# Expert slot pipeline: loop start, steady-state waits, and the point where row ids are kept

A Trainium2 kernel in raw Bass, reviewed for correctness before it was run.

## The reference

~~~python
import numpy as np
import jax
import jax.numpy as jnp
def _softmax(x, axis=-1):
    return jax.nn.softmax(x, axis=axis)
def _gelu(x):
    return jax.nn.gelu(x, approximate=True)
def _silu(x):
    return jax.nn.silu(x)
def _sigmoid(x):
    return jax.nn.sigmoid(x)
def _layernorm(x, axis=-1, eps=1e-05):
    m = jnp.mean(x, axis=axis, keepdims=True)
    v = jnp.var(x, axis=axis, keepdims=True)
    return (x - m) / jnp.sqrt(v + eps)
def _scatter_add(tgt, idx, src, axis=0):
    return tgt.at[idx].add(src)
def _segment_sum(src, seg, n):
    return jax.ops.segment_sum(src, seg, n)
kernel_name = 'mk_macaron_d1_jaxref_r8_f65872'
def setup_inputs(seed: int=0):
    np.random.seed(seed)
    _w = jnp.asarray
    def _L0_attn_setup():
        import jax, jax.numpy as jnp
        import numpy as np
        HEADS = 8
        DIM_HEAD = 128
        ATTN_MATRIX_SCALE = 1.5
        SCALE = DIM_HEAD ** (-0.5)
        def _split_heads(t):
            b, n, _ = t.shape
            t = t.reshape(b, n, HEADS, DIM_HEAD)
            return t.transpose(2, 0, 1, 3).reshape(HEADS, b * n, DIM_HEAD)
        key = jax.random.key(seed)
        ks = jax.random.split(key, 7)
        b, n, m = (2, 256, 256)
        qd, cd, inner = (128, 96, HEADS * DIM_HEAD)
        x = jax.random.normal(ks[0], (b, n, qd), dtype=jnp.float32)
        context = jax.random.normal(ks[1], (b, m, cd), dtype=jnp.float32)
        Wq = jax.random.normal(ks[2], (qd, inner), dtype=jnp.float32) * qd ** (-0.5)
        Wk = jax.random.normal(ks[3], (cd, inner), dtype=jnp.float32) * cd ** (-0.5)
        Wv = jax.random.normal(ks[4], (cd, inner), dtype=jnp.float32) * cd ** (-0.5)
        Wout = jax.random.normal(ks[5], (inner, qd), dtype=jnp.float32) * inner ** (-0.5)
        bout = jnp.zeros((qd,), dtype=jnp.float32)
        return {'x': x, 'context': context, 'Wq': Wq, 'Wk': Wk, 'Wv': Wv, 'Wout': Wout, 'bout': bout}
    _L0_attn_in = _L0_attn_setup()
    def _L0_ffn_setup():
        import jax, jax.numpy as jnp
        import numpy as np
        D_MODEL = 128
        D_FF = 512
        NUM_EXPERTS = 8
        key = jax.random.key(seed)
        ks = jax.random.split(key, 8)
        scale_in = 1.0 / np.sqrt(D_MODEL)
        scale_ff = 1.0 / np.sqrt(D_FF)
        x = jax.random.normal(ks[0], (4, 256, D_MODEL), dtype=jnp.float32)
        gate_w = jax.random.uniform(ks[1], (NUM_EXPERTS, D_MODEL), jnp.float32, -scale_in, scale_in)
        gate_b = jax.random.uniform(ks[2], (NUM_EXPERTS,), jnp.float32, -scale_in, scale_in)
        expert_bias = jnp.zeros((NUM_EXPERTS,), dtype=jnp.float32)
        w1 = jax.random.uniform(ks[3], (NUM_EXPERTS, D_MODEL, D_FF), jnp.float32, -scale_in, scale_in)
        b1 = jax.random.uniform(ks[4], (NUM_EXPERTS, D_FF), jnp.float32, -scale_in, scale_in)
        w2 = jax.random.uniform(ks[5], (NUM_EXPERTS, D_FF, D_MODEL), jnp.float32, -scale_ff, scale_ff)
        b2 = jax.random.uniform(ks[6], (NUM_EXPERTS, D_MODEL), jnp.float32, -scale_ff, scale_ff)
        return {'x': x, 'gate_w': gate_w, 'gate_b': gate_b, 'expert_bias': expert_bias, 'w1': w1, 'b1': b1, 'w2': w2, 'b2': b2}
    _L0_ffn_in = _L0_ffn_setup()
    _d = {'L0_attn_x': _L0_attn_in['x'], 'L0_attn_context': _L0_attn_in['context'], 'L0_attn_Wq': _L0_attn_in['Wq'], 'L0_attn_Wk': _L0_attn_in['Wk'], 'L0_attn_Wv': _L0_attn_in['Wv'], 'L0_attn_Wout': _L0_attn_in['Wout'], 'L0_attn_bout': _L0_attn_in['bout'], 'L0_ffn_gate_w': _L0_ffn_in['gate_w'], 'L0_ffn_gate_b': _L0_ffn_in['gate_b'], 'L0_ffn_expert_bias': _L0_ffn_in['expert_bias'], 'L0_ffn_w1': _L0_ffn_in['w1'], 'L0_ffn_b1': _L0_ffn_in['b1'], 'L0_ffn_w2': _L0_ffn_in['w2'], 'L0_ffn_b2': _L0_ffn_in['b2']}
    _x0 = _d['L0_attn_x']
    _d['L0_attn_x'] = jax.random.normal(jax.random.fold_in(jax.random.key(seed), 1), (16, 256, 128), dtype=_x0.dtype)
    del _x0
    return _d
def reference(L0_attn_x, L0_attn_context, L0_attn_Wq, L0_attn_Wk, L0_attn_Wv, L0_attn_Wout, L0_attn_bout, L0_ffn_gate_w, L0_ffn_gate_b, L0_ffn_expert_bias, L0_ffn_w1, L0_ffn_b1, L0_ffn_w2, L0_ffn_b2):
    def _L0_attn_ref(x, context, Wq, Wk, Wv, Wout, bout):
        import jax, jax.numpy as jnp
        import numpy as np
        HEADS = 8
        DIM_HEAD = 128
        ATTN_MATRIX_SCALE = 1.5
        SCALE = DIM_HEAD ** (-0.5)
        def _split_heads(t):
            b, n, _ = t.shape
            t = t.reshape(b, n, HEADS, DIM_HEAD)
            return t.transpose(2, 0, 1, 3).reshape(HEADS, b * n, DIM_HEAD)
        b, n, _ = x.shape
        qh = _split_heads(jnp.einsum('bnq,qi->bni', x, Wq))
        kh = _split_heads(jnp.einsum('bmc,ci->bmi', context, Wk))
        vh = _split_heads(jnp.einsum('bmc,ci->bmi', context, Wv))
        sim = jnp.einsum('hid,hjd->hij', qh, kh) * SCALE
        mean = jnp.mean(sim, axis=-1, keepdims=True)
        sim = (sim - mean) * ATTN_MATRIX_SCALE + mean
        attn = jax.nn.softmax(sim, axis=-1)
        out = jnp.einsum('hij,hjd->hid', attn, vh)
        out = out.reshape(HEADS, b, n, DIM_HEAD).transpose(1, 2, 0, 3)
        out = out.reshape(b, n, HEADS * DIM_HEAD)
        return jnp.einsum('bni,iq->bnq', out, Wout) + bout
    def _L0_ffn_ref(x, gate_w, gate_b, expert_bias, w1, b1, w2, b2):
        import jax, jax.numpy as jnp
        import numpy as np
        D_MODEL = 128
        D_FF = 512
        NUM_EXPERTS = 8
        gate_logits = jnp.einsum('bsd,ed->bse', x, gate_w) + gate_b + expert_bias
        top_idx = jnp.argmax(gate_logits, axis=-1)
        out = jnp.zeros_like(x)
        for e in range(NUM_EXPERTS):
            mask = (top_idx == e)[..., None].astype(x.dtype)
            h = jax.nn.relu(jnp.einsum('bsd,df->bsf', x, w1[e]) + b1[e])
            y = jnp.einsum('bsf,fd->bsd', h, w2[e]) + b2[e]
            out = out + mask * y
        return out
    x = L0_attn_x
    x = x + 0.5 * _L0_ffn_ref(_layernorm(x, axis=-1), L0_ffn_gate_w, L0_ffn_gate_b, L0_ffn_expert_bias, L0_ffn_w1, L0_ffn_b1, L0_ffn_w2, L0_ffn_b2)
    x = x + _L0_attn_ref(_layernorm(x, axis=-1), L0_attn_context, L0_attn_Wq, L0_attn_Wk, L0_attn_Wv, L0_attn_Wout, L0_attn_bout)
    x = x + 0.5 * _L0_ffn_ref(_layernorm(x, axis=-1), L0_ffn_gate_w, L0_ffn_gate_b, L0_ffn_expert_bias, L0_ffn_w1, L0_ffn_b1, L0_ffn_w2, L0_ffn_b2)
    return x
_drawn_inputs = setup_inputs
def setup_inputs(seed=0):
    import zlib
    import numpy as np
    out = dict(_drawn_inputs(seed))
    spreads = {'L0_attn_bout': (0.0, 0.1), 'L0_ffn_expert_bias': (0.0, 0.1)}
    factors = {}
    for name, (base, spread) in spreads.items():
        noise = np.random.default_rng([zlib.crc32(name.encode()), seed]).standard_normal(out[name].shape)
        drawn = base * np.exp(spread * noise) if base else spread * noise
        out[name] = jnp.asarray(drawn.astype(out[name].dtype))
    for name, factor in factors.items():
        out[name] = (out[name] * factor).astype(out[name].dtype)
    return out
~~~

## The kernel before

This version passed the check below.

Parts that the change does not touch are left out, as marked.

~~~python
import concourse.bass as bass
from concourse import mybir
from contextlib import ExitStack
P = 128
EPS = 1e-05
def macaron_kernel(nc, x, context, Wq, Wk, Wv, Wout, bout, gate_w, gate_b, expert_bias, w1, b1, w2, b2, out):
    fp32, f32r, i32, bf16 = (mybir.dt.float32, mybir.dt.float32r, mybir.dt.int32, mybir.dt.bfloat16)
    ALU = mybir.AluOpType
    ACT = mybir.ActivationFunctionType
    AX = mybir.AxisListType
    ds = bass.ds
    N = x.shape[0] * x.shape[1]
    D = x.shape[2]
    T = N // P
    KEYS = context.shape[0] * context.shape[1]
    KC = KEYS // P
    C = context.shape[2]
    H = Wq.shape[1] // D
    SCALE = float(D) ** -0.5
    SHARPEN = 1.5
    E, F = w1.shape[0], w1.shape[2]
    FC = F // P
    SLOTS = T + E - 1
    G = 4
    NG = T // G
    ROW = D + 3
    ID, SHIFT, RSTD = D, D + 1, D + 2
    x_rows = x.rearrange("b n d -> (b n) d").rearrange("(p t) d -> p t d", t=T)
    out_rows = out.rearrange("b n d -> (b n) d")
    x1 = nc.dram_tensor("x1", [N, D], fp32, kind="Internal").ap()
    slots = [nc.dram_tensor(f"slots{r}", [SLOTS * P, ROW], fp32, kind="Internal").ap() for r in range(2)]
# ... lines 32 to 34 left out
    with ctx:
        def sb(name, shape, dt, where=ctx):
            return where.enter_context(nc.sbuf_tensor(name, shape, dt))
        def sem(name):
            return ctx.enter_context(nc.semaphore(name))
        ROWS = sb("rows", [P, T, ROW], fp32)
# ... lines 41 to 43 left out
        MH = sb("m_hi", [P, H, KEYS], f32r)
        ML = sb("m_lo", [P, H, KEYS], f32r)
        VWH = sb("vw_hi", [P, H, KC, D], f32r)
        VWL = sb("vw_lo", [P, H, KC, D], f32r)
        XN = [sb(f"xn{k}", [P, G, D], fp32) for k in range(2)]
        XNT = sb("xnT", [P, G * P], fp32)
        IDN = sb("ident", [P, P], fp32)
        BEFORE = sb("before", [P, P], bf16)
        ONES = sb("ones", [P, P], bf16)
        FILL = sb("fill", [P, ROW], fp32)
        NHALF = sb("nhalf", [P, G], fp32)
        GWR = sb("gate_w", [E, D], fp32)
        GWT = sb("gate_wT", [P, E], fp32)
        GB = sb("gate_b", [P, E], fp32)
        EB = sb("expert_bias", [P, E], fp32)
        BO = sb("bout", [P, 1], fp32)
        PREF = sb("pref", [P, E], fp32)
        TIDX = sb("tile_index", [P, SLOTS], fp32)
        BN = [sb(f"bn{k}", [P, G, 6], fp32) for k in range(2)]
        MV = [sb(f"mean_var{k}", [P, G, 2], fp32) for k in range(2)]
        VE = [sb(f"var_eps{k}", [P, G], fp32) for k in range(2)]
        RS = [sb(f"rstd{k}", [P, G], fp32) for k in range(2)]
        SH = [sb(f"shift{k}", [P, G], fp32) for k in range(2)]
        LG = sb("logits", [P, T, E], fp32)
        MX = sb("row_max", [P, T], fp32)
        OH = sb("onehot", [P, E, T], bf16)
        POS = sb("pos", [P, T], i32)
        CNT = sb("counts", [P, 6, E], fp32)
        CNTI = sb("counts_int", [P, 2, E], i32)
        ET = sb("expert_of_tile", [P, SLOTS], i32)
        ETF = sb("expert_of_tile_f", [P, SLOTS], fp32)
        SEL = sb("sel", [P, SLOTS, E - 1], fp32)
        WRK = sb("route_work", [P, E, T], fp32)
        ONF = sb("ones_f", [P, 1], fp32)
        with ExitStack() as prep:
            WRAW = sb("w_raw", [P, E * F], fp32, prep)
            CTX = sb("ctx", [P, KC, C], fp32, prep)
            CTXT = sb("ctxT", [C, KEYS], fp32, prep)
            WQR = sb("wq", [P, H, D], fp32, prep)
            WKR = sb("wk", [C, H, D], fp32, prep)
            WVR = sb("wv", [C, H, D], fp32, prep)
            WOR = sb("wout", [P, H, D], fp32, prep)
            WQT = sb("wqT", [P, P], fp32, prep)
            KT = sb("kT", [P, KEYS], fp32, prep)
            VT = sb("vT", [P, KEYS], fp32, prep)
            MT = sb("m_tmp", [P, KEYS], fp32, prep)
            SM = sb("m_sum", [P, 2], fp32, prep)
        with ExitStack() as ffn:
            B1 = sb("b1", [P, E, F], fp32, ffn)
            B2 = sb("b2", [P, E, D], fp32, ffn)
            NX = 6
            XS = sb("slot_rows", [P, NX, ROW], fp32, ffn)
            RES = sb("result_rows", [P, NX, D], fp32, ffn)
            IDS = sb("result_ids", [P, NX], i32, ffn)
            XSN = sb("slot_xn", [P, 2, D], fp32, ffn)
            XTH = sb("slot_xT_hi", [P, 2, P], f32r, ffn)
            XTL = sb("slot_xT_lo", [P, 2, P], f32r, ffn)
            HB = sb("h", [P, 3, F], fp32, ffn)
            HTH = sb("hT_hi", [P, 2, FC * P], f32r, ffn)
            HTL = sb("hT_lo", [P, 2, FC * P], f32r, ffn)
            XB = sb("x_b2", [P, 2, D], fp32, ffn)
            XB2 = sb("x_b2_y", [P, 2, D], fp32, ffn)
            YT = sb("y_lo_half", [P, 2, D], fp32, ffn)
        with ExitStack() as att:
            PTH = sb("probsT_hi", [P, 2, KC, G * P], f32r, att)
            PTL = sb("probsT_lo", [P, 2, KC, G * P], f32r, att)
            PR = sb("probs", [P, 4, KEYS], fp32, att)
            AXH = sb("xT_hi", [P, 2, G * P], f32r, att)
            AXL = sb("xT_lo", [P, 2, G * P], f32r, att)
            OT = sb("oT", [P, G * P], fp32, att)
            NM = sb("neg_max", [P, 4], fp32, att)
            SU = sb("row_sum", [P, 4], fp32, att)
            RI = sb("row_inv", [P, 4], fp32, att)
        BK = [ctx.enter_context(nc.psum_tensor(f"bank{i}", [P, 512], fp32)) for i in range(8)]
# ... lines 118 to 144 left out
        bias_half = [sem(f"bias_half{r}") for r in range(2)]
        slot_in = [[sem(f"slot_in{r}_{k}") for k in range(NX)] for r in range(2)]
        slot_out = [[sem(f"slot_out{r}_{k}") for k in range(NX)] for r in range(2)]
        s_xn, s_xT, s_xhi, s_xlo, s_h, s_hb, s_hT, s_hhi, s_hlo, s_y, s_xb, s_yb, s_fin, s_ids, s_x2 = (
            [sem(f"{n}{r}") for r in range(2)] for n in
            ("slot_xn_ready", "slot_xT_ps", "slot_xT_hi_ready", "slot_xT_lo_ready", "h_ps", "h_ready", "hT_ps",
             "hT_hi_ready", "hT_lo_ready", "y_ps", "y_hi_added", "y_lo_half", "slot_done", "ids_kept", "x_b2_ready"))
        x1_in = [sem("x1_first"), sem("x1_rest")]
        xT_hi, xT_lo = sem("xT_hi_ready"), sem("xT_lo_ready")
        scores, neg_max, probs, row_inv, normed = (sem("scores"), sem("neg_max_ready"), sem("probs_ready"),
                                                   sem("row_inv_ready"), sem("probs_normed"))
        pT_ps, pT_hi, pT_lo, av = sem("probsT_ps"), sem("probsT_hi_ready"), sem("probsT_lo_ready"), sem("av_done")
        o_kept, oT_ps, x2_ready = sem("o_kept"), sem("oT_ps"), sem("x2_ready")
        block = ctx.enter_context(nc.Block())
        HG = H * G
        BODY = 2 * HG
        UNITS = NG * HG
        LAG_T, LAG_AV = 2, 7
        def looped(it):
            return not isinstance(it, int)
        def rounds(eng, slot):
            for n in range(BODY + LAG_AV):
                slot(n, 0)
            with eng.Fori(1, NG // 2) as it:
                for n in range(LAG_AV, BODY + LAG_AV):
                    slot(n, it)
        def at_step(n, it, s, back=0):
            return [n // HG] if n % HG == s and (n // HG >= back or looped(it)) else []
        def group_tile(g, it):
            return (G * g + 2 * G * it) % T if looped(it) else G * g
        GATE, ATT = 0, 1
        def shifted(g, it, k=2):
            return g + k * it if looped(it) else g
        def tiles(eng, step, lags):
            full = (SLOTS - NX) // NX
            for m in range(NX):
                step(m, 0)
            with eng.Fori(0, full) as it:
                for m in range(NX, 2 * NX):
                    step(m, it)
            for m in range(NX * (full + 1), SLOTS + lags):
                step(m, 0)
        def live(m, lag):
            return 0 <= m - lag < SLOTS
        def tile_ap(ap2, m, it):
            return ap2[:, ds(m + NX * it, 1), :] if not isinstance(it, int) else ap2[:, m:m + 1, :]
        def expert(eng, j, it):
            at = ET[0:1, j:j + 1] if isinstance(it, int) else ET[0:1, ds(j + NX * it, 1)]
            return eng.value_load(at, min_val=0, max_val=E - 1)
        def apart(eng, passed):
            eng.sem_inc(passed, 1)
        @block.sync
        def _(sp):
            sp.dma_start(ROWS[:, :, 0:D], x_rows).then_inc(x_in, 16)
            sp.dma_start(GWR[:, :], gate_w).then_inc(small_in, 16)
            sp.dma_start(GB[:, :], gate_b.partition_broadcast(P)).then_inc(small_in, 16)
            sp.dma_start(EB[:, :], expert_bias.partition_broadcast(P)).then_inc(small_in, 16)
            sp.dma_start(BO[:, :], bout.rearrange("(d a) -> d a", a=1)).then_inc(small_in, 16)
            sp.dma_start(WRAW[:, :].rearrange("p (e f) -> p e f", e=E),
                         w1.rearrange("e d f -> d e f")).then_inc(w1_in, 16)
            sp.dma_start(CTX[:, :, :], context.rearrange("b m c -> (b m) c").rearrange("(k p) c -> p k c", p=P))\
                .then_inc(attw_in, 16)
            sp.dma_start(WQR[:, :, :], Wq.rearrange("d (h q) -> d h q", h=H)).then_inc(attw_in, 16)
            sp.dma_start(WKR[:, :, :], Wk.rearrange("c (h q) -> c h q", h=H)).then_inc(attw_in, 16)
            sp.dma_start(WVR[:, :, :], Wv.rearrange("c (h q) -> c h q", h=H)).then_inc(attw_in, 16)
            sp.dma_start(WOR[:, :, :], Wout.rearrange("(h p) q -> p h q", h=H)).then_inc(attw_in, 16)
            sp.wait_ge(w_lo, 1)
            for e in range(E):
                sp.dma_start(WRAW[:, e * F:(e + 1) * F].rearrange("p (c d) -> p c d", c=FC),
                             w2[e].rearrange("(c p) d -> p c d", p=P)).then_inc(w2_in, 16)
            def experts(r):
                if r == 0:
                    sp.wait_ge(w_lo, 2)
                    sp.wait_ge(m_lo, H)
                    sp.wait_ge(vw_lo, H)
                    sp.wait_ge(prep_v, H)
                else:
                    sp.wait_ge(av, UNITS)
                    sp.wait_ge(logits_kept, 2 * NG)
                sp.dma_start(B1[:, :, :], b1.partition_broadcast(P)).then_inc(bias_in[r], 16)
                sp.dma_start(B2[:, :, :], b2.partition_broadcast(P)).then_inc(bias_in[r], 16)
                sp.wait_ge(sorted_rows[r], 16 * T)
                slot_tiles = slots[r].rearrange("(j p) w -> p j w", p=P)
                def load(m, it):
                    if not live(m, 0):
                        return
                    if m >= NX:
                        sp.wait_ge(s_x2[r], m - NX + 1 + NX * it)
                        sp.wait_ge(s_ids[r], m - NX + 1 + NX * it)
                    sp.dma_start(XS[:, m % NX:m % NX + 1, :], tile_ap(slot_tiles, m, it))\
                        .then_inc(slot_in[r][m % NX], 16)
                tiles(sp, load, 0)
            experts(0)
            for k in range(NX):
                sp.wait_ge(slot_out[0][k], 16 * ((SLOTS - 1 - k) // NX + 1))
            sp.dma_start(ROWS[:, 0:G, 0:D], x1_rows[:, 0:G, :]).then_inc(x1_in[0], 16)
            sp.dma_start(ROWS[:, G:T, 0:D], x1_rows[:, G:T, :]).then_inc(x1_in[1], 16)
            experts(1)
            for k in range(NX):
                sp.wait_ge(slot_out[1][k], 16 * ((SLOTS - 1 - k) // NX + 1))
        @block.gpsimd
        def _(pool):
            pool.memset(IDN[:, :], 0.0).then_inc(zeroed, 1)
            pool.memset(BEFORE[:, :], 0.0).then_inc(zeroed, 1)
            pool.memset(FILL[:, :], 0.0).then_inc(zeroed, 1)
            pool.memset(ONES[:, :], 1.0)
            pool.memset(NHALF[:, :], -0.5)
            pool.memset(ONF[:, :], 1.0)
            pool.wait_ge(zeroed, 3)
            pool.affine_select(out=IDN[:, :], in_=IDN[:, :], compare_op=ALU.not_equal, fill=1.0, base=0,
                               pattern=[[-1, P]], channel_multiplier=1)
            pool.affine_select(out=BEFORE[:, :], in_=BEFORE[:, :], compare_op=ALU.is_ge, fill=1.0, base=0,
                               pattern=[[-1, P]], channel_multiplier=1)
            pool.iota(PREF[:, :], pattern=[[-1, E]], base=E, channel_multiplier=0,
                      allow_small_or_imprecise_dtypes=True)
            pool.iota(TIDX[:, :], pattern=[[1, SLOTS]], base=0, channel_multiplier=0,
                      allow_small_or_imprecise_dtypes=True).then_inc(consts_ready, 1)
            pool.iota(FILL[:, ID:ID + 1].bitcast(i32), pattern=[[0, 1]], base=N, channel_multiplier=0)\
                .then_inc(fill_ready, 1)
            pool.iota(ROWS[:, :, ID].bitcast(i32), pattern=[[1, T]], base=0, channel_multiplier=T)\
                .then_inc(consts_ready, 1)
            def rstd(kind, job):
                pool.wait_ge(ln_ve[kind], job + 1)
                pool.tensor_tensor(RS[kind][:, :], VE[kind][:, :], NHALF[:, :], ALU.pow).then_inc(ln_rstd[kind], 1)
            with pool.Fori(0, NG) as g:
                rstd(GATE, g)
            def sort_rows(r):
                pool.wait_ge(slots_filled, 32)
                pool.wait_ge(routed[r], 1)
                pool.wait_ge(ln_keep, NG * (r + 1))
                for t in range(T):
                    pool.indirect_dma_start(slots[r][:, :],
                                            bass.IndirectOffsetOnAxis(ap=POS[:, t:t + 1], axis=0),
                                            ROWS[:, t, :], None).then_inc(sorted_rows[r], 16)
            def experts(r):
                pool.wait_ge(bias_half[r], 1)
                def step(m, it):
                    if live(m, 4):
                        j = m - 4
                        e = expert(pool, j, it)
                        pool.wait_ge(slot_in[r][j % NX], 16 * (j // NX + 1) + 16 * it)
                        if j >= 2:
                            pool.wait_ge(s_xb[r], j - 1 + NX * it)
                        pool.tensor_tensor(XB[:, j % 2, :].unsqueeze(1), XS[:, j % NX, 0:D].unsqueeze(1),
                                           B2[:, ds(e, 1), :], ALU.add).then_inc(s_x2[r], 1)
                    if live(m, 5):
                        j = m - 5
                        pool.wait_ge(s_xb[r], j + 1 + NX * it)
                        if j >= NX:
                            pool.wait_ge(slot_out[r][j % NX], 16 * (j // NX) + 16 * it)
                        pool.tensor_tensor(RES[:, j % NX, :], XB2[:, j % 2, :], YT[:, j % 2, :], ALU.add)\
                            .then_inc(s_fin[r], 1)
                        pool.wait_ge(s_fin[r], j + 1 + NX * it)
                        apart(pool, pool_passed)
                        pool.indirect_dma_start(
                            ffn_dst[r], bass.IndirectOffsetOnAxis(ap=IDS[:, j % NX:j % NX + 1], axis=0),
                            RES[:, j % NX, :], None, bounds_check=N - 1, oob_is_err=False)\
                            .then_inc(slot_out[r][j % NX], 16)
                tiles(pool, step, 5)
            sort_rows(0)
            experts(0)
            rstd(ATT, 0)
            def slot(n, it):
                pool.wait_ge(row_inv, n + 1 + BODY * it)
                apart(pool, pool_passed)
                pool.tensor_scalar(PR[:, n % 4, :], PR[:, n % 4, :], RI[:, n % 4:n % 4 + 1], 1.0,
                                   ALU.mult, ALU.mult).then_inc(normed, 1)
                for g in at_step(n, it, 12):
                    rstd(ATT, shifted(g + 1, it))
                for g in at_step(n, it, 26, 1):
                    rstd(GATE, shifted(NG + g - 1, it))
            rounds(pool, slot)
            rstd(GATE, 2 * NG - 1)
            sort_rows(1)
            experts(1)
        @block.scalar
        def _(act):
            act.wait_ge(fill_ready, 1)
# ... lines 323 to 327 left out
            def norm(kind, job, t0, tiles_):
                act.wait_ge(ln_shift[kind], job + 1)
                if looped(job) or job:
                    act.wait_ge(ln_T[kind], job)
                for i in tiles_:
# ... lines 333 to 338 left out
            def raw_evac(job, bank):
                act.wait_ge(ln_T[GATE], job + 1)
                if looped(job) or job:
                    act.wait_ge(logit_ps, job)
                act.activation(XNT[:, :], BK[bank][:, :], ACT.Copy).then_inc(raw_T, 1)
            act.wait_ge(x_in, 16)
            norm(GATE, 0, 0, range(G))
            with act.Fori(1, NG) as g:
                raw_evac(g - 1, 6)
                norm(GATE, g, G * g, range(G))
            raw_evac(NG - 1, 6)
            act.wait_ge(ctxT_ps, 1)
            act.activation(CTXT[:, :], BK[0][0:C, :], ACT.Copy).then_inc(ctxT_ready, 1)
            def qk(h):
                act.wait_ge(prep_qk_ps, h + 1)
                if h:
                    act.wait_ge(m_ps, h)
                act.activation(WQT[:, :], BK[0][:, 0:P], ACT.Copy)
                act.activation(KT[:, :], BK[1][:, :], ACT.Copy).then_inc(prep_qk, 1)
            def products(h):
                act.wait_ge(m_ps, h + 1)
                if h:
                    act.wait_ge(m_lo, h)
                act.activation(MT[:, :], BK[3][:, :], ACT.Copy, scale=SHARPEN * SCALE, accum_out=SM[:, 0:1])\
                    .then_inc(m_tmp, 1)
                act.wait_ge(vw_ps, h + 1)
                act.activation(VWH[:, h, :, :].rearrange("p c d -> p (c d)"), BK[4][:, :], ACT.Copy)\
                    .then_inc(vw_hi, 1)
            for h in range(H):
                qk(h)
                products(h)
            act.wait_ge(w2_in, 16 * E)
            for c in range(2):
                eh = E // 2
                last = act.activation(
                    W2HL[:, c * eh:(c + 1) * eh, :, 0, :].rearrange("p e c d -> p (e c) d"),
                    WRAW[:, c * eh * F:(c + 1) * eh * F].rearrange("p (a d) -> p a d", d=D), ACT.Copy)
            last.then_inc(w_hi, 1)
            def experts(r):
                def slot_norm(m, it):
                    act.wait_ge(slot_in[r][m % NX], 16 * (m // NX + 1) + 16 * it)
                    if m >= 2:
                        act.wait_ge(s_xT[r], m - 1 + NX * it)
                    act.activation(XSN[:, m % 2, :], XS[:, m % NX, 0:D], ACT.Identity,
                                   bias=XS[:, m % NX, SHIFT:SHIFT + 1], scale=XS[:, m % NX, RSTD:RSTD + 1])\
                        .then_inc(s_xn[r], 1)
                def step(m, it):
                    if live(m, 0):
                        act.wait_ge(s_xT[r], m + 1 + NX * it)
                        if m >= 2:
                            act.wait_ge(s_h[r], m - 1 + NX * it)
                        act.activation(XTH[:, m % 2, :], BK[m % 2][:, 0:P], ACT.Copy).then_inc(s_xhi[r], 1)
                    if live(m, -1):
                        slot_norm(m + 1, it)
                    if live(m, 5):
                        j = m - 5
                        act.wait_ge(s_y[r], j + 1 + NX * it)
                        if j >= 2:
                            act.wait_ge(s_fin[r], j - 1 + NX * it)
                        act.activation(YT[:, j % 2, :], BK[6 + j % 2][:, D:2 * D], ACT.Copy, scale=0.5)\
                            .then_inc(s_yb[r], 1)
                    if live(m, 3):
                        j = m - 3
                        act.wait_ge(s_hT[r], j + 1 + NX * it)
                        if j >= 2:
                            act.wait_ge(s_y[r], j - 1 + NX * it)
                        act.activation(HTH[:, j % 2, :], BK[4 + j % 2][:, :], ACT.Relu).then_inc(s_hhi[r], 1)
                slot_norm(0, 0)
                tiles(act, step, 5)
            experts(0)
            act.wait_ge(x1_in[0], 16)
            norm(ATT, 0, 0, range(G))
            def xT_evac(g, it):
                act.wait_ge(ln_T[ATT], shifted(g, it) + 1)
                act.activation(AXH[:, g % 2, :], BK[6][:, :], ACT.Copy).then_inc(xT_hi, 1)
            xT_evac(0, 0)
            def slot(n, it):
                if n >= LAG_T:
                    u = n - LAG_T
                    act.wait_ge(pT_ps, u + 1 + BODY * it)
                    if u % G == 0 and (u // G >= 2 or looped(it)):
                        act.wait_ge(av, G * (u // G) - G + BODY * it)
                    act.activation(PTH[:, (u // G) % 2, :, (u % G) * P:(u % G + 1) * P],
                                   BK[2 + u % 2][:, :].rearrange("p (c q) -> p c q", c=KC), ACT.Copy)\
                        .then_inc(pT_hi, 1)
                act.wait_ge(neg_max, n + 1 + BODY * it)
                if n >= 4:
                    act.wait_ge(pT_ps, n - 3 + BODY * it)
                act.activation(PR[:, n % 4, :], BK[n % 2][:, :], ACT.Exp, bias=NM[:, n % 4:n % 4 + 1],
                               accum_out=SU[:, n % 4:n % 4 + 1]).then_inc(probs, 1)
                for half in range(2):
                    for g in at_step(n, it, 14 + half):
                        norm(ATT, shifted(g + 1, it), group_tile(g + 1, it), range(2 * half, 2 * half + 2))
                for g in at_step(n, it, 18):
# ... lines 433 to 440 left out
            def o_evac(g, it):
                act.wait_ge(av, HG * (g + 1) + BODY * it)
                if g >= 1 or looped(it):
                    act.wait_ge(oT_ps, g + 2 * it)
                act.activation(OT[:, :], BK[4 + g % 2][:, :], ACT.Identity, bias=BO[:, 0:1]).then_inc(o_kept, 1)
# ... lines 446 to 451 left out
        def _(dve):
            v = nc.vector
            def row_of(t):
                return ROWS[:, t, 0:D] if isinstance(t, int) else ROWS[:, ds(t, 1), 0:D].rearrange("p a d -> p (a d)")
            def stats(kind, job, t0, tiles_):
                apart(dve, dve_passed)
# ... lines 458 to 461 left out
            def moments(kind, job):
                dve.wait_ge(ln_bn[kind], job + 1)
                if looped(job) or job:
                    dve.wait_ge(ln_xn[kind], job)
                apart(dve, dve_passed)
# ... lines 467 to 510 left out
                link(v.tensor_scalar(CNTI[:, 1, :], CNTI[:, 0, :], 7, None, ALU.arith_shift_right))
                link(v.tensor_copy(c(2), CNTI[:, 1, :]))
                link(v.tensor_tensor_scan(c(3), ONF[:, 0:1].to_broadcast([P, E]), c(2), 0.0, ALU.mult, ALU.add))
                link(v.tensor_tensor(c(4), c(3), c(2), ALU.subtract))
                link(v.tensor_scalar(c(4), c(4), float(P), None, ALU.mult))
                link(v.tensor_tensor(c(5), c(0), c(1), ALU.subtract))
                link(v.tensor_tensor(c(4), c(4), c(5), ALU.subtract))
                link(v.tensor_tensor(flat(WRK), flat(WRK), total, ALU.subtract))
                link(v.tensor_tensor(flat(WRK), flat(WRK), rank, ALU.add))
                link(v.tensor_tensor(WRK[:, :, :], WRK[:, :, :], c(4).unsqueeze(2).to_broadcast([P, E, T]), ALU.add))
                link(v.tensor_tensor(WRK[:, :, :], WRK[:, :, :], OH[:, :, :], ALU.mult))
                link(v.tensor_reduce(MX[:, :], WRK[:, :, :].rearrange("p e t -> p t e"), AX.X, ALU.add))
                link(v.tensor_copy(POS[:, :], MX[:, :]))
                link(v.tensor_tensor(SEL[:, :, :], CNT[:, 3, 0:E - 1].unsqueeze(1).to_broadcast([P, SLOTS, E - 1]),
                                     TIDX[:, :].unsqueeze(2).to_broadcast([P, SLOTS, E - 1]), ALU.is_le))
                link(v.tensor_reduce(ETF[:, :], SEL[:, :, :], AX.X, ALU.add))
                v.tensor_copy(ET[:, :], ETF[:, :]).then_inc(routed[r], 1)
            def split_w1():
                dve.wait_ge(w_hi, 1)
                flat = lambda a: a[:, :, :].rearrange("p e f -> p (e f)")
                v.tensor_tensor(flat(W1L), WRAW[:, :], flat(W1H).bitcast(fp32), ALU.subtract).then_inc(w_lo, 1)
            def experts(r):
                dve.wait_ge(bias_in[r], 32)
                v.tensor_scalar(B2[:, :, :], B2[:, :, :], 0.5, None, ALU.mult).then_inc(bias_half[r], 1)
                def step(m, it):
                    if live(m, 0):
                        dve.wait_ge(s_xhi[r], m + 1 + NX * it)
                        v.tensor_tensor(XTL[:, m % 2, :], BK[m % 2][:, 0:P], XTH[:, m % 2, :].bitcast(fp32),
                                        ALU.subtract).then_inc(s_xlo[r], 1)
                        dve.wait_ge(slot_in[r][m % NX], 16 * (m // NX + 1) + 16 * it)
                        if m >= NX:
                            dve.wait_ge(slot_out[r][m % NX], 16 * (m // NX) + 16 * it)
                        v.tensor_copy(IDS[:, m % NX:m % NX + 1], XS[:, m % NX, ID:ID + 1].bitcast(i32))\
                            .then_inc(s_ids[r], 1)
                    if live(m, 5):
                        j = m - 5
                        dve.wait_ge(s_yb[r], j + 1 + NX * it)
                        dve.wait_ge(s_x2[r], j + 1 + NX * it)
                        v.scalar_tensor_tensor(out=XB2[:, j % 2, :], in0=BK[6 + j % 2][:, 0:D], scalar=0.5,
                                               in1=XB[:, j % 2, :], op0=ALU.mult, op1=ALU.add).then_inc(s_xb[r], 1)
                    if live(m, 1):
                        j = m - 1
                        e = expert(dve, j, it)
                        dve.wait_ge(s_h[r], j + 1 + NX * it)
                        if j >= 3:
                            dve.wait_ge(s_hT[r], j - 2 + NX * it)
                        v.tensor_tensor(HB[:, j % 3, :].unsqueeze(1), BK[2 + j % 2][:, :].unsqueeze(1),
                                        B1[:, ds(e, 1), :], ALU.add).then_inc(s_hb[r], 1)
                    if live(m, 3):
                        j = m - 3
                        dve.wait_ge(s_hhi[r], j + 1 + NX * it)
                        v.scalar_tensor_tensor(out=HTL[:, j % 2, :], in0=BK[4 + j % 2][:, :], scalar=0.0,
                                               in1=HTH[:, j % 2, :].bitcast(fp32), op0=ALU.max,
                                               op1=ALU.subtract).then_inc(s_hlo[r], 1)
                tiles(dve, step, 5)
            dve.wait_ge(x_in, 16)
            dve.wait_ge(consts_ready, 2)
            dve.wait_ge(small_in, 64)
            dve.wait_ge(gate_ps, 1)
            v.tensor_copy(GWT[:, :], BK[5][:, 0:E]).then_inc(gate_ready, 1)
            stats(GATE, 0, 0, range(G))
            moments(GATE, 0)
            shift(GATE, 0, 0)
            with dve.Fori(1, NG) as g:
                stats(GATE, g, G * g, range(G))
                moments(GATE, g)
                shift(GATE, g, G * g)
                keep_logits(g - 1, G * g - G)
            keep_logits(NG - 1, T - G)
            route_rows(0)
            split_w1()
            for h in range(H):
                dve.wait_ge(prep_v_ps, h + 1)
                if h:
# ... lines 585 to 619 left out
            def slot(n, it):
# ... lines 621 to 631 left out
                for i in range(G):
                    for g in at_step(n, it, 7 + i):
                        if n == 7 and not looped(it):
                            dve.wait_ge(x1_in[1], 16)
                        stats(ATT, shifted(g + 1, it), group_tile(g + 1, it), [i])
# ... lines 637 to 663 left out
            keep_logits(2 * NG - 1, T - G)
            route_rows(1)
            experts(1)
        @block.tensor
        def _(pe):
            def xn_transposes(kind, job, bank):
                pe.wait_ge(ln_xn[kind], job + 1)
                for i in range(G):
                    last = pe.transpose(BK[bank][:, i * P:(i + 1) * P], XN[kind][:, i, :], IDN[:, :])
                last.then_inc(ln_T[kind], 1)
            def gate_logits(job):
                pe.wait_ge(raw_T, job + 1)
                for i in range(G):
                    last = pe.matmul(BK[7][:, i * E:(i + 1) * E], XNT[:, i * P:(i + 1) * P], GWT[:, :],
                                     start=True, stop=True)
                last.then_inc(logit_ps, 1)
            def ranks(r):
                pe.wait_ge(onehot_ready[r], 1)
                rhs = OH[:, :, :].rearrange("p e t -> p (e t)")
                pe.matmul(BK[7][:, 0:E * T], BEFORE[:, :], rhs, start=True, stop=True)
                pe.matmul(BK[7][:, E * T:2 * E * T], ONES[:, :], rhs, start=True, stop=True).then_inc(rank_ps[r], 1)
            def three(out, wh, wl, mh, ml, start, stop):
                pe.matmul(out, wh, mh, start=start, stop=False)
                pe.matmul(out, wh, ml, start=False, stop=False)
                return pe.matmul(out, wl, mh, start=False, stop=stop)
            def experts(r):
                def step(m, it):
                    if live(m, 0):
                        pe.wait_ge(s_xn[r], m + 1 + NX * it)
                        if m >= 2:
                            pe.wait_ge(s_xlo[r], m - 1 + NX * it)
                        pe.transpose(BK[m % 2][:, 0:P], XSN[:, m % 2, :], IDN[:, :]).then_inc(s_xT[r], 1)
                    if live(m, 1):
                        j = m - 1
                        e = expert(pe, j, it)
                        pe.wait_ge(s_xlo[r], j + 1 + NX * it)
                        if j >= 2:
                            pe.wait_ge(s_hb[r], j - 1 + NX * it)
                        three(BK[2 + j % 2][:, :].unsqueeze(1), XTH[:, j % 2, :], XTL[:, j % 2, :],
                              W1H[:, ds(e, 1), :], W1L[:, ds(e, 1), :], True, True).then_inc(s_h[r], 1)
                    if live(m, 3):
                        j = m - 3
                        pe.wait_ge(s_hb[r], j + 1 + NX * it)
                        if j >= 2:
                            pe.wait_ge(s_hlo[r], j - 1 + NX * it)
                        for c in range(FC):
                            last = pe.transpose(BK[4 + j % 2][:, c * P:(c + 1) * P], HB[:, j % 3, c * P:(c + 1) * P],
                                                IDN[:, :])
                        last.then_inc(s_hT[r], 1)
                    if live(m, 4):
                        j = m - 4
                        e = expert(pe, j, it)
                        pe.wait_ge(s_hlo[r], j + 1 + NX * it)
                        if j >= 2:
                            pe.wait_ge(s_xb[r], j - 1 + NX * it)
                        for c in range(FC):
                            pe.matmul(BK[6 + j % 2][:, 0:2 * D].rearrange("p (a s d) -> p a s d", a=1, s=2),
                                      HTH[:, j % 2, c * P:(c + 1) * P], W2HL[:, ds(e, 1), c, :, :],
                                      start=(c == 0), stop=False)
                            last = pe.matmul(BK[6 + j % 2][:, 0:D].unsqueeze(1), HTL[:, j % 2, c * P:(c + 1) * P],
                                             W2HL[:, ds(e, 1), c, 0, :], start=False, stop=(c == FC - 1))
                        last.then_inc(s_y[r], 1)
                tiles(pe, step, 4)
            pe.wait_ge(consts_ready, 2)
            pe.wait_ge(small_in, 64)
            pe.transpose(BK[5][:, 0:E], GWR[:, :], IDN[0:E, 0:E]).then_inc(gate_ps, 1)
            pe.wait_ge(gate_ready, 1)
            xn_transposes(GATE, 0, 6)
            gate_logits(0)
            with pe.Fori(1, NG) as g:
                xn_transposes(GATE, g, 6)
                pe.wait_ge(logits_kept, g)
                gate_logits(g)
            pe.wait_ge(logits_kept, NG)
            ranks(0)
            pe.wait_ge(attw_in, 16 * 5)
            for c in range(KC):
                last = pe.transpose(BK[0][0:C, c * P:(c + 1) * P], CTX[:, c, :], IDN[:, :])
            last.then_inc(ctxT_ps, 1)
            pe.wait_ge(ctxT_ready, 1)
            def head_inputs(h):
                if h:
                    pe.wait_ge(prep_qk, h)
# ... lines 747 to 772 left out
            def slot(n, it):
# ... lines 774 to 793 left out
                if n >= LAG_AV:
# ... lines 795 to 797 left out
                    if c == 0:
                        pe.wait_ge(pT_lo, G * hh + G + BODY * it)
                        if h == 0 and (g >= 2 or looped(it)):
                            pe.wait_ge(o_kept, g - 1 + 2 * it)
                    three(BK[4 + g % 2][:, :], VWH[:, h, c, :], VWL[:, h, c, :], PTH[:, hh % 2, c, :],
# ... lines 803 to 826 left out
_INS = ["L0_attn_x", "L0_attn_context", "L0_attn_Wq", "L0_attn_Wk", "L0_attn_Wv", "L0_attn_Wout", "L0_attn_bout",
        "L0_ffn_gate_w", "L0_ffn_gate_b", "L0_ffn_expert_bias", "L0_ffn_w1", "L0_ffn_b1", "L0_ffn_w2", "L0_ffn_b2"]
def kernel(**inputs):
    import numpy as _np
    import concourse.bacc as _bacc
    from concourse import mybir as _mybir
    from concourse.bass_utils import run_bass_kernel_spmd as _run
    nc = _bacc.Bacc("TRN2", target_bir_lowering=False, num_devices=1)
    arrays, args = {}, []
    for name in _INS:
        a = _np.ascontiguousarray(inputs[name])
        arrays[f"in_{name}"] = a
        args.append(nc.dram_tensor(f"in_{name}", a.shape, _mybir.dt.from_np(a.dtype), kind="ExternalInput").ap())
    shape = tuple(inputs["L0_attn_x"].shape)
    out = nc.dram_tensor("out_0", shape, _mybir.dt.float32, kind="ExternalOutput").ap()
    macaron_kernel(nc, *args, out)
    r = _run(nc, [arrays], core_ids=[0])
    return r.results[0]["out_0"]
~~~

## The change

The slot-tile pipeline of the two expert phases now unrolls its first twelve tiles, and the hardware loop begins at trip 1, so every looped trip is in steady state. A helper, `later`, makes each buffer-reuse wait apply on all looped trips instead of depending on the static tile number. The copy of row ids into `IDS` moves four stages later on the vector engine, so it no longer stalls on a recent scatter. The GpSimd engine now waits for the ids explicitly before it scatters results.

~~~diff
--- before.py
+++ after.py
@@ -176,15 +176,17 @@
         def shifted(g, it, k=2):
             return g + k * it if looped(it) else g
         def tiles(eng, step, lags):
             full = (SLOTS - NX) // NX
-            for m in range(NX):
+            for m in range(2 * NX):
                 step(m, 0)
-            with eng.Fori(0, full) as it:
+            with eng.Fori(1, full) as it:
                 for m in range(NX, 2 * NX):
                     step(m, it)
             for m in range(NX * (full + 1), SLOTS + lags):
                 step(m, 0)
+        def later(j, k, it):
+            return j >= k or looped(it)
         def live(m, lag):
             return 0 <= m - lag < SLOTS
         def tile_ap(ap2, m, it):
             return ap2[:, ds(m + NX * it, 1), :] if not isinstance(it, int) else ap2[:, m:m + 1, :]
@@ -227,9 +229,9 @@
                 slot_tiles = slots[r].rearrange("(j p) w -> p j w", p=P)
                 def load(m, it):
                     if not live(m, 0):
                         return
-                    if m >= NX:
+                    if later(m, NX, it):
                         sp.wait_ge(s_x2[r], m - NX + 1 + NX * it)
                         sp.wait_ge(s_ids[r], m - NX + 1 + NX * it)
                     sp.dma_start(XS[:, m % NX:m % NX + 1, :], tile_ap(slot_tiles, m, it))\
                         .then_inc(slot_in[r][m % NX], 16)
@@ -282,16 +284,17 @@
                     if live(m, 4):
                         j = m - 4
                         e = expert(pool, j, it)
                         pool.wait_ge(slot_in[r][j % NX], 16 * (j // NX + 1) + 16 * it)
-                        if j >= 2:
+                        if later(j, 2, it):
                             pool.wait_ge(s_xb[r], j - 1 + NX * it)
                         pool.tensor_tensor(XB[:, j % 2, :].unsqueeze(1), XS[:, j % NX, 0:D].unsqueeze(1),
                                            B2[:, ds(e, 1), :], ALU.add).then_inc(s_x2[r], 1)
                     if live(m, 5):
                         j = m - 5
                         pool.wait_ge(s_xb[r], j + 1 + NX * it)
-                        if j >= NX:
+                        pool.wait_ge(s_ids[r], j + 1 + NX * it)
+                        if later(j, NX, it):
                             pool.wait_ge(slot_out[r][j % NX], 16 * (j // NX) + 16 * it)
                         pool.tensor_tensor(RES[:, j % NX, :], XB2[:, j % 2, :], YT[:, j % 2, :], ALU.add)\
                             .then_inc(s_fin[r], 1)
                         pool.wait_ge(s_fin[r], j + 1 + NX * it)
@@ -376,32 +379,32 @@
             last.then_inc(w_hi, 1)
             def experts(r):
                 def slot_norm(m, it):
                     act.wait_ge(slot_in[r][m % NX], 16 * (m // NX + 1) + 16 * it)
-                    if m >= 2:
+                    if later(m, 2, it):
                         act.wait_ge(s_xT[r], m - 1 + NX * it)
                     act.activation(XSN[:, m % 2, :], XS[:, m % NX, 0:D], ACT.Identity,
                                    bias=XS[:, m % NX, SHIFT:SHIFT + 1], scale=XS[:, m % NX, RSTD:RSTD + 1])\
                         .then_inc(s_xn[r], 1)
                 def step(m, it):
                     if live(m, 0):
                         act.wait_ge(s_xT[r], m + 1 + NX * it)
-                        if m >= 2:
+                        if later(m, 2, it):
                             act.wait_ge(s_h[r], m - 1 + NX * it)
                         act.activation(XTH[:, m % 2, :], BK[m % 2][:, 0:P], ACT.Copy).then_inc(s_xhi[r], 1)
                     if live(m, -1):
                         slot_norm(m + 1, it)
                     if live(m, 5):
                         j = m - 5
                         act.wait_ge(s_y[r], j + 1 + NX * it)
-                        if j >= 2:
+                        if later(j, 2, it):
                             act.wait_ge(s_fin[r], j - 1 + NX * it)
                         act.activation(YT[:, j % 2, :], BK[6 + j % 2][:, D:2 * D], ACT.Copy, scale=0.5)\
                             .then_inc(s_yb[r], 1)
                     if live(m, 3):
                         j = m - 3
                         act.wait_ge(s_hT[r], j + 1 + NX * it)
-                        if j >= 2:
+                        if later(j, 2, it):
                             act.wait_ge(s_y[r], j - 1 + NX * it)
                         act.activation(HTH[:, j % 2, :], BK[4 + j % 2][:, :], ACT.Relu).then_inc(s_hhi[r], 1)
                 slot_norm(0, 0)
                 tiles(act, step, 5)
@@ -536,12 +539,14 @@
                     if live(m, 0):
                         dve.wait_ge(s_xhi[r], m + 1 + NX * it)
                         v.tensor_tensor(XTL[:, m % 2, :], BK[m % 2][:, 0:P], XTH[:, m % 2, :].bitcast(fp32),
                                         ALU.subtract).then_inc(s_xlo[r], 1)
-                        dve.wait_ge(slot_in[r][m % NX], 16 * (m // NX + 1) + 16 * it)
-                        if m >= NX:
-                            dve.wait_ge(slot_out[r][m % NX], 16 * (m // NX) + 16 * it)
-                        v.tensor_copy(IDS[:, m % NX:m % NX + 1], XS[:, m % NX, ID:ID + 1].bitcast(i32))\
+                    if live(m, 4):
+                        j = m - 4
+                        dve.wait_ge(slot_in[r][j % NX], 16 * (j // NX + 1) + 16 * it)
+                        if later(j, NX, it):
+                            dve.wait_ge(slot_out[r][j % NX], 16 * (j // NX) + 16 * it)
+                        v.tensor_copy(IDS[:, j % NX:j % NX + 1], XS[:, j % NX, ID:ID + 1].bitcast(i32))\
                             .then_inc(s_ids[r], 1)
                     if live(m, 5):
                         j = m - 5
                         dve.wait_ge(s_yb[r], j + 1 + NX * it)
@@ -551,9 +556,9 @@
                     if live(m, 1):
                         j = m - 1
                         e = expert(dve, j, it)
                         dve.wait_ge(s_h[r], j + 1 + NX * it)
-                        if j >= 3:
+                        if later(j, 3, it):
                             dve.wait_ge(s_hT[r], j - 2 + NX * it)
                         v.tensor_tensor(HB[:, j % 3, :].unsqueeze(1), BK[2 + j % 2][:, :].unsqueeze(1),
                                         B1[:, ds(e, 1), :], ALU.add).then_inc(s_hb[r], 1)
                     if live(m, 3):
@@ -689,23 +694,23 @@
             def experts(r):
                 def step(m, it):
                     if live(m, 0):
                         pe.wait_ge(s_xn[r], m + 1 + NX * it)
-                        if m >= 2:
+                        if later(m, 2, it):
                             pe.wait_ge(s_xlo[r], m - 1 + NX * it)
                         pe.transpose(BK[m % 2][:, 0:P], XSN[:, m % 2, :], IDN[:, :]).then_inc(s_xT[r], 1)
                     if live(m, 1):
                         j = m - 1
                         e = expert(pe, j, it)
                         pe.wait_ge(s_xlo[r], j + 1 + NX * it)
-                        if j >= 2:
+                        if later(j, 2, it):
                             pe.wait_ge(s_hb[r], j - 1 + NX * it)
                         three(BK[2 + j % 2][:, :].unsqueeze(1), XTH[:, j % 2, :], XTL[:, j % 2, :],
                               W1H[:, ds(e, 1), :], W1L[:, ds(e, 1), :], True, True).then_inc(s_h[r], 1)
                     if live(m, 3):
                         j = m - 3
                         pe.wait_ge(s_hb[r], j + 1 + NX * it)
-                        if j >= 2:
+                        if later(j, 2, it):
                             pe.wait_ge(s_hlo[r], j - 1 + NX * it)
                         for c in range(FC):
                             last = pe.transpose(BK[4 + j % 2][:, c * P:(c + 1) * P], HB[:, j % 3, c * P:(c + 1) * P],
                                                 IDN[:, :])
@@ -713,9 +718,9 @@
                     if live(m, 4):
                         j = m - 4
                         e = expert(pe, j, it)
                         pe.wait_ge(s_hlo[r], j + 1 + NX * it)
-                        if j >= 2:
+                        if later(j, 2, it):
                             pe.wait_ge(s_xb[r], j - 1 + NX * it)
                         for c in range(FC):
                             pe.matmul(BK[6 + j % 2][:, 0:2 * D].rearrange("p (a s d) -> p a s d", a=1, s=2),
                                       HTH[:, j % 2, c * P:(c + 1) * P], W2HL[:, ds(e, 1), c, :, :],
~~~

## The check

The check is the build for the chip, then a run in the instruction-level simulator with its race detector on. The run must end, and the outputs must be finite and agree with the reference within bounds. The ways it can end:

A. it passes
B. a data race: two accesses to the same memory (SBUF, PSUM or DRAM) that nothing orders, a PSUM bank conflict among them
C. a semaphore race: a wait that different increments can meet, or an increment or clear that is not ordered with a wait and can change what the wait sees
D. deadlock or hang: instructions wait on each other for ever, whether the build finds the cycle, the simulator stops, or the run times out
E. NaN or inf turns up in an output or on the way
F. wrong values: finite, but they differ from the reference by more than the check allows
G. a read of memory that was never written or still holds another tile's data, or an access out of bounds
H. the build refuses the kernel: no space, an operand or instruction that the hardware rules do not allow, or a check of the builder such as low-precision accumulation
I. the chip stops the program with an error

## The review, before the run

**Loop coverage.** T = 32, so `SLOTS` = 39, `NX` = 6 and `full` = 5.
- The prologue now does steps 0–11. `eng.Fori(1, full)` runs trips 1–4 over m = 6..11, which is tiles 12–35. The tail starts at 36.
- No tile is skipped or repeated. The largest looped index is 11 + 24 = 35, inside `ET` and the slot tensor.
- `slot_norm(12, 4)` at the loop's end is tile 36 and waits for 16·3 + 64 = 112, the seventh load of slot 0. That is right.

**`later`.** In the loop the real tile is j + 6·it with it ≥ 1, so it is at least 7. Every distance used (2, 3, 6) is valid.
- For j = 1, `s_fin` is awaited at 0 + 6·it, which covers tile j−2.
- For j = 1..5, `slot_out` is awaited at 16·it, which is exactly the earlier scatters on that slot.
- In the prologue `it` is an int, so the plain `j >= k` test holds. Tiles 1–5 correctly skip the `slot_out` wait.

**`IDS`, the place that deserves the least trust.** DVE writes ids of tile j at step j+4, after `slot_in` and after `slot_out` of tile j−6.
- The scatter used to learn of the ids through `s_xb`, because the copy came five steps earlier. It now has `pool.wait_ge(s_ids[r], j + 1 + NX * it)`. The write precedes the read, and the next write follows the scatter's completion.

**`XS` reuse.** Load m waits for `s_x2` and `s_ids` of m−6.
- The Pool and DVE reads are covered directly.
- The ScalarE read in `slot_norm` is covered through xn → transpose → `s_xhi` → DVE → `s_ids`. DVE still passes `s_xhi` for that tile before it reaches the ids copy.

**Deadlock from the later `s_ids`.** `slot_norm(m+1)` in ACT step m needs load m+1, so it needs ids and x2 of tile m−5.
- The ids come in DVE step m−1, right after `s_xhi(m-1)`, which ACT issued in step m−1.
- x2 comes in Pool step m−1 and needs xb(m−7) from DVE step m−2.
- ids(m−4) in DVE step m needs the scatter of m−10, issued in Pool step m−5.
- At the start, load 6 needs ids(0) from DVE step 4 and x2(0) from Pool step 4. ACT asks for it in step 5.
- Every edge points to an earlier step, or to an earlier stage of the same step. There is no cycle.

**Other buffers.**
- `RES`: Pool now waits for `slot_out` on every looped tile. This is needed because DVE's wait moved.
- `YT` and `XB2`: ACT waits for `s_fin(j-2)`, and DVE's `XB2` write follows `s_yb(j)`.
- `XB`: Pool waits for xb(j−2).
- `XTH`/`XTL`: `s_h(m-2)` guards both, directly and through `s_xhi`.
- `HB`: three deep, guarded by hT(j−3).
- `HTH`/`HTL`: guarded by y(j−2), for `HTL` through `s_hhi`.

**PSUM.** Banks 0/1 wait for xlo, 2/3 for hb, 4/5 for hlo and 6/7 for xb. In the pairs that ACT and DVE both read, DVE waits for ACT's semaphore, so the two reads of one bank do not overlap.

**Semaphores.** The next load on a `slot_in` waits for all readers. The next scatter on a `slot_out` follows both its Pool wait and DVE's ids. Only one DMA per semaphore is in flight, and no wait can be met early by a later one. The final SP totals match 7 or 6 tiles per slot.

**Rounds and aliasing.** Round 1 and the attention buffers are still gated by SP's waits on all `slot_out[0]`. The last scatter follows `s_ids(38)`, so the moved DVE reads of `XS` fall inside that gate.

**Tail.** DVE and Pool run to step 43. The ids stage ends at step 42 and covers tile 38.

**Numerics and build.** The arithmetic, operands and dtypes are unchanged. The unrolling adds instructions and `value_load` calls, and looped waits gain only a few new expressions. Register pressure is the small remaining risk.

Chances: A 90%, B 3%, C 2%, D 2%, E 0.5%, F 0.5%, G 0.5%, H 1%, I 0.5%.

Forecast: A

## The result

The version passed the check.

## Which parts matter

Each of these was run through the same check:

- the change without its part at lines 231 to 293 (from `if m >= NX:`) of the kernel before: passed the check
- the change without its part at lines 396 to 543 (from `if j >= 2:`) of the kernel before: passed the check

## Why

**Loop split.** With T = 32 and E = 8, `SLOTS` is 39 and `full` is 5. The prologue `for m in range(2 * NX):` does steps 0 to 11, `eng.Fori(1, full)` runs four trips for steps 12 to 35, and the tail starts at 36. Moving only one of the two bounds would skip or repeat six steps and put every semaphore count out (not run).

**`IDS` written again.** The vector engine now writes ids at stage 4, so j is 2 to 7 inside the loop. At the old stage m was 6 to 11, and a plain `if m >= NX:` was always true there. At the new stage a plain `j >= NX` would drop the `slot_out` wait for j = 2 to 5. Take j = 2 on trip 1, which is tile 8: its copy overwrites the ids that tile 2's scatter reads. No other wait on that scatter comes before the copy, because the GpSimd wait for the same slot stands later in the chain. `if later(j, NX, it):` keeps it, waiting for 16·0 + 16·1 = 16. A static test at this spot would leave the copy unordered against that scatter's completion (not run).

**`IDS` read by the scatter.** `pool.wait_ge(s_ids[r], j + 1 + NX * it)` orders it directly. The run without lines 231 to 293 lacks this wait and passed. There the order comes from `s_xb`: the vector engine copies the ids of tile j in step j+4 and increments `s_xb` for it in step j+5, and GpSimd waits for that.

**`RES` used again.** That same run also lacks the GpSimd `slot_out` wait for j = 1 to 5 in the loop. The vector engine's own `slot_out` wait comes before ids(j), then xb(j), which GpSimd awaits before writing `RES`. The added wait is a second lock.

**`YT` used again.** In the loop only j = 1 gains the `s_fin` wait. The run without lines 396 to 543 drops it, puts the ids copy back at stage 0, and passed. Take tile 7, whose `YT` write is in step 12. Before it, in the same step, `slot_norm` waits for the load of tile 13. That load waits for `s_x2` to reach 8, and GpSimd adds tile 7 only after its own wait on `s_fin` for tile 5, the last reader of that half of `YT`. The chain covers it.

**The other `later` calls.** On the tensor engine, in `load`, and in most scalar-engine guards, the loop's static index is already at or above the distance. They change nothing there.

**No cycle from the later `s_ids`.** In scalar step m, `slot_norm(m + 1, it)` needs load m+1, which needs ids(m−5) from vector step m−1. A stage-5 copy placed below the `s_yb` wait would close a cycle. In the scalar stream `slot_norm` stands before the `YT` activation. In the vector stream the copy would stand after the wait on `s_yb`. `slot_norm` would then wait for the copy, and the copy for the `YT` activation behind `slot_norm`, first when load 6 needs ids(0) (not run).

**Not settled.** The two parts were left out one at a time, never together. The longer prologue was never run alone. No timing is shown, so whether the later ids copy saves a stall is unknown.

## On a chip

The pass says nothing of real timing or speed, and no chip run is shown. The Trainium skill, "VectorE: DVE Perf Modes", reports that a same-engine read-after-write on VectorE without a semaphore can read stale data on trn2; the cross-engine hand-overs of the stages checked here carry semaphores, while the partial run without the `s_ids` wait leans on vector-engine order, which the simulator accepted and a chip was not shown to.

## The review in hindsight

The forecast was right. Two steps decided it: counting 12 + 24 steps plus the tail against 39 tiles, and tracing the later `s_ids` through load m+1 to show that every edge goes back to an earlier step or stage.

One statement was too strong: "This is needed because DVE's wait moved", about the GpSimd `slot_out` wait before `RES`. The run without lines 231 to 293 passed without that wait for j = 1 to 5. The vector engine's wait moved, but it still stands before ids(j), and xb(j) still follows it, so the GpSimd wait on `s_xb` already carried the order. In the same way "The scatter used to learn of the ids through `s_xb`" suggests that this link was lost, though the copy is still one step ahead of it.

The review singled out j = 1 for `s_fin` and j = 1 to 5 for `slot_out`, but did not say that most other `later` guards change nothing on a looped trip. Only the guards with j = 1 to 5 on GpSimd, j = 2 to 5 on the vector engine's ids, and j = 1 for `YT` do.

## What to carry to other kernels

When a stage moves to another lag in a software pipeline, recompute the range of its index inside the loop: a static guard that was always true at the old lag can drop its wait at the new one. Then trace the moved increment through every engine that awaits it, in step and code order, to rule out a cycle. Before calling an added wait necessary, look for a longer chain that already orders the accesses; here two parts with such waits were each left out and the check still passed.
